# A change to a kernel

A Trainium2 kernel in raw Bass for eight cores. Each change is traced through the code before it is run; then its result is given, and at the end why.

## The inputs

From the reference program:

~~~python
kernel_name = 'mk_seq_postln_d1_jaxref_1024_c9778b'
def setup_inputs(seed: int = 0):
    np.random.seed(seed)
    _w = jnp.asarray
    def _L0_attn_setup():
        import jax, jax.numpy as jnp
        import numpy as np
        HEADS = 16
        DIM_HEAD = 64
        WINDOW = 128
        LOOK_BACKWARD = 1
        LOOK_FORWARD = 0
        THETA = 10000.0
        PAD_VALUE = -1
        def look_around(x, backward, forward, pad_value, axis):
            w = x.shape[axis]
            size = backward + forward + 1
            pads = [(0, 0)] * x.ndim
            pads[axis] = (backward, forward)
            p = jnp.pad(x, pads, constant_values=pad_value)
            segs = [jax.lax.slice_in_dim(p, s, s + w, axis=axis) for s in range(size)]
            return jnp.concatenate(segs, axis=axis + 1)
        def rotate_half(t):
            t1, t2 = jnp.split(t, 2, axis=-1)
            return jnp.concatenate([-t2, t1], axis=-1)
        key = jax.random.key(seed)
        k1, k2, k3 = jax.random.split(key, 3)
        dim = 1024
        x = jax.random.normal(k1, (4, 4096, dim), dtype=jnp.float32)
        W_qkv = jax.random.normal(k2, (dim, 3 * HEADS * DIM_HEAD), dtype=jnp.float32) * dim ** (-0.5)
        W_out = jax.random.normal(k3, (HEADS * DIM_HEAD, dim), dtype=jnp.float32) * (HEADS * DIM_HEAD) ** (-0.5)
        return {'x': x, 'W_qkv': W_qkv, 'W_out': W_out}
    _L0_attn_in = _L0_attn_setup()
    def _L0_ffn_setup():
        import jax, jax.numpy as jnp
        import numpy as np
        DIM = 1024
        HIDDEN = 3072
        SCALE = 1.0 / 127.0
        def _dequant(w_int, dtype):
            return w_int.astype(dtype) * jnp.asarray(SCALE, dtype)
        key = jax.random.key(seed)
        k_x, k_g, k_u, k_d = jax.random.split(key, 4)
        x = jax.random.normal(k_x, (4, 2048, DIM), dtype=jnp.float32)
        w_gate = jax.random.randint(k_g, (HIDDEN, DIM), -127, 128, dtype=jnp.int32)
        w_up = jax.random.randint(k_u, (HIDDEN, DIM), -127, 128, dtype=jnp.int32)
        w_down = jax.random.randint(k_d, (DIM, HIDDEN), -127, 128, dtype=jnp.int32)
        return {'x': x, 'w_gate': w_gate, 'w_up': w_up, 'w_down': w_down}
    _L0_ffn_in = _L0_ffn_setup()
    _d = {
        "L0_attn_x": _L0_attn_in["x"],
        "L0_attn_W_qkv": _L0_attn_in["W_qkv"],
        "L0_attn_W_out": _L0_attn_in["W_out"],
        "L0_ffn_w_gate": _L0_ffn_in["w_gate"],
        "L0_ffn_w_up": _L0_ffn_in["w_up"],
        "L0_ffn_w_down": _L0_ffn_in["w_down"],
    }
    _x0 = _d["L0_attn_x"]
    _d["L0_attn_x"] = jax.random.normal(jax.random.fold_in(jax.random.key(seed), 1), (16, 2048, 1024), dtype=_x0.dtype)
    del _x0
    return _d
~~~

## The kernel

This version passes the check below. Parts that the changes do not touch are left out, as marked.

~~~python
import numpy as np
import ml_dtypes
import concourse.bass as bass
import concourse.mybir as mybir
from concourse.bass_utils import run_bass_kernel_spmd
from contextlib import ExitStack
F32 = mybir.dt.float32
F16 = mybir.dt.float16
BF16 = mybir.dt.bfloat16
I32 = mybir.dt.int32
AF = mybir.ActivationFunctionType
ALU = mybir.AluOpType
NCORES = 8
B, S, D = 16, 2048, 1024
H, DH, WS = 16, 64, 128
HID = 3072
SEQ_PER_CORE = B // NCORES
TOK = SEQ_PER_CORE * S
TILE = 512
NT = TOK // TILE
TPS = NT // SEQ_PER_CORE
WPT = TILE // WS
DC = D // 128
HC = HID // 128
NPAIR = 8
NQKV = 24
LEAD = 7
ORDER = [0, 1, 2, 16, 17, 18, 19] + list(range(3, 16)) + [20, 21, 22, 23]
PLACE = {g: k for k, g in enumerate(ORDER)}
SLOT = {(22 * k) // 16: ORDER[LEAD + k] for k in range(NQKV - LEAD)}
SLOT_1 = {hc: 10 + hc for hc in range(6)}
SLOT_1.update({8 + 2 * k: 16 + k for k in range(8)})
AMONG_0 = {0: [(0, 10), (0, 11)], 1: [(0, 12)], 2: [(0, 13)], 3: [(0, 14), (0, 15)], 5: [(1, 0)], 6: [(1, 1)], 7: [(1, 2)]}
FREE_1 = [2, 2, 7, 8, 9, 10, 13, 14]
THETA = 10000.0
ESHIFT = 5.0
EPS = 1e-5
WD_AFTER = {hc: (2 * hc, 2 * hc + 2) for hc in range(12)}
QKV_BANK = [0, 1, 2, 3] + [(4, 6, 7, 5)[i % 4] for i in range(20)]
QKV_BANK_1 = [6, 7, 6, 0, 4, 0, 4, 0, 4] + [(6, 7, 5, 4)[i % 4] for i in range(15)]
QK_BANK_0 = [4, 5, 6, 7, 4, 5, 6, 7] + [6, 7] * 4
V_BANKS_0 = [4, 5, 6, 7, 0, 1, 2, 3]
D_BANK = [6, 7, 6, 7, 6, 7, 6, 7]
O_BANK = [[7, 6], [7, 6], [7, 6], [6, 7]]
def bank_of(t, i):
    if t == 0:
        return QK_BANK_0[i]
    return QKV_BANK_1[i] if t == 1 else QKV_BANK[PLACE[i]]
def gu_bank(t, hc):
    if t == NT - 1 and hc >= 2:
        return 6 if hc == 2 else 2 * ((hc - 1) % 2)
    return 2 * (hc % 2)
def slot_of(t):
    return SLOT if t else SLOT_1
def unit_of(t, u):
    if t == 0:
        return 2 * (u // 2 % 2) + u % 2, u // 4
    return u // 4, u % 4
# ... lines 59 to 82 left out
def build_core_program():
    nc = bass.Bass("TRN2", target_bir_lowering=False)
    x_fm = nc.dram_tensor("x_fm", [SEQ_PER_CORE, D, S], F32, kind="ExternalInput").ap()
    x_tm = nc.dram_tensor("x_tm", [SEQ_PER_CORE, S, D], F32, kind="ExternalInput").ap()
    wqk_d = nc.dram_tensor("wqk_d", [16, 128, 1024], F32, kind="ExternalInput").ap()
    wv_d = nc.dram_tensor("wv_d", [8, 128, 1024], F32, kind="ExternalInput").ap()
    wo_d = nc.dram_tensor("wo_d", [8, 128, 1024], F32, kind="ExternalInput").ap()
    wgu_d = nc.dram_tensor("wgu_d", [HC, 128, 2048], I32, kind="ExternalInput").ap()
    wd_d = nc.dram_tensor("wd_d", [HC, 128, 1024], I32, kind="ExternalInput").ap()
    out_tm = nc.dram_tensor("out_tm", [SEQ_PER_CORE, S, D], F32, kind="ExternalOutput").ap()
    cst = {k: nc.inline_tensor(v, "c_" + k).ap() for k, v in _host_tables().items()}
    with ExitStack() as top:
        sb = lambda name, shape, dt: top.enter_context(nc.sbuf_tensor(name, shape, dt))
# ... lines 96 to 101 left out
        wo = sb("wo", [128, 8 * 1024], F16)
        wd = sb("wd", [128, HC * 1024], BF16)
# ... lines 104 to 106 left out
        x16 = sb("x16", [128, DC * TILE], F16)
# ... lines 108 to 112 left out
        pt = [sb(f"pt{i}", [128, 1024], F16) for i in range(2)]
# ... lines 114 to 116 left out
        r1 = sb("r1", [128, 1024], F16)
# ... lines 118 to 127 left out
        ps = lambda name, shape: top.enter_context(nc.psum_tensor(name, shape, F32))
# ... lines 129 to 131 left out
        def bank(b):
            if b < 4:
                return sc[:, b * 512:(b + 1) * 512]
            if b < 6:
                return pvb[:, (b - 4) * 512:(b - 3) * 512]
            return dn[:, (b - 6) * 512:(b - 5) * 512]
        names = ["const", "tab", "ones", "x16a", "x16b", "wo", "wd", "xt0_ld2", "xt0_ld3",
                 "qk_mm", "v_mm", "s_mm", "pv_mm", "t_mm", "o_mm", "ty_mm", "g_mm", "u_mm", "d_mm",
                 "qk_ev", "v_ev", "exp", "t_ev", "ty_ev", "silu", "ln1", "rstd1", "ln2", "rstd2",
                 "rope_c", "rope_s", "rope", "mask", "rec", "nrm", "r1", "bn1", "ag1", "y", "h",
                 "r2", "bn2", "ag2", "fin", "carry"]
        names += [f"{n}{i}" for n in ("gu_ld", "qk_ld") for i in range(3)]
        names += [f"{n}{i}" for n in ("rot", "xt_ld", "out_st") for i in range(2)]
# ... lines 145 to 148 left out
        G = {n: top.enter_context(nc.semaphore("s_" + n)) for n in names}
        gu_ld = [G[f"gu_ld{i}"] for i in range(3)]
# ... lines 151 to 156 left out
        g0_ld = [G[f"g0_ld{i}"] for i in range(12)]
        wv_ld = [G[f"wv{i}"] for i in range(DC)]
        rot0 = [G[f"rot0_{i}"] for i in range(8)]
        h16 = h_sb.ap().bitcast(F16)
        q0_home = [h16[:, i * 1024:(i + 1) * 1024] for i in range(12)]
        q0_home += [gu[i // 2].ap().bitcast(F16)[:, (i % 2) * 1024:(i % 2 + 1) * 1024] for i in range(4)]
        g0_home = [wd[:, i * 2048:(i + 1) * 2048] for i in range(12)]
        spare = [y_tm.ap().bitcast(F16)[:, i * 1024:(i + 1) * 1024] for i in range(4)]
        spare += [y_fm.ap().bitcast(F16)[:, i * 1024:(i + 1) * 1024] for i in range(4)]
        spare += [r2[i // 2].ap().bitcast(F16)[:, (i % 2) * 1024:(i % 2 + 1) * 1024] for i in range(4)]
        def raw_of(t, j):
            if t == 0 and j >= 2:
                return spare[2 * j - 4]
            return spare[2 * j + 4] if t == 1 and j in (2, 3) else qraw[j % 2].ap()
        def rot_of(t, j):
            if t == 0 and j >= 2:
                return spare[2 * j - 3]
            return spare[2 * j + 5] if t == 1 and j in (2, 3) else rotb[j % 2].ap()
        def rot_done(t, j):
            if t == 0:
                return rot0[j], 64
            if t == 1:
                return (rot0[j], 128) if j in (2, 3) else (rot[j % 2], 64 * (1 if j < 2 else j // 2))
            return rot[j % 2], 64 * (3 + 4 * (t - 2) + j // 2 + 1)
        wd16 = wd.ap().bitcast(F16)
        attn0 = [wd16[:, (20 + i) * 1024:(21 + i) * 1024] for i in range(WPT)]
        pt_of = lambda t, u: wd16[:, (16 + u % 4) * 1024:(17 + u % 4) * 1024] if t == 0 and u % 4 >= 2 else pt[u % 2].ap()
        attn0_w = wd16[:, 20480:24576].rearrange("p (w c) -> p w c", w=WPT)
        gx_home = [x16.ap().bitcast(BF16)[:, i * 2048:(i + 1) * 2048] for i in range(2)]
        gx_home += [wv.ap().bitcast(BF16)[:, i * 2048:(i + 1) * 2048] for i in range(4)]
        xt0 = [gu[2].ap().bitcast(F16)[:, i * 1024:(i + 1) * 1024] for i in range(2)]
        k3 = k_sb.ap().rearrange("p (c n) -> p c n", c=DC)
        q3 = q_sb.ap().rearrange("p (c n) -> p c n", c=DC)
        y3 = y_fm.ap().rearrange("p (c n) -> p c n", c=DC)
# ... lines 191 to 197 left out
        def ty_bank(t, w):
            if t == NT - 1 and w == 2:
                return trbf_last
            return trbf[w] if t else trbf0[w]
# ... lines 202 to 204 left out
        def ring(n):
            return n if n < 24 * (NT - 1) + 9 else n - 6
        def rows_of(t, w):
            c0 = (t % TPS) * TILE + w * 128
            return t // TPS, c0, c0 + 128
        def on_tensor(e):
            def qkv(t, i):
                dst = bank(bank_of(t, i))
                if i == 0 and t:
                    e.wait_ge(G["x16a"], 16 * (t + 1))
                    e.wait_ge(G["x16b"], 16 * (t + 1))
                if t > 1 and PLACE[i] in (5, 6):
                    e.wait_ge(G["r1"], 8 * (t - 1) + PLACE[i] + 2)
                if t == 0:
                    if i < 4:
                        e.wait_ge(G["v_ev"], i + 1)
                    else:
                        e.wait_ge(G["qk_ev"], i - 3 if i < 8 else i - 1)
                elif t == 1 and i < 12:
                    if i in (3, 4):
                        e.wait_ge(G["exp"] if i == 3 else G["nrm"], 15 if i == 3 else 8)
                    elif i < 9:
                        e.wait_ge(G["qk_ev"], 15 + i if i < 3 else 16 + i - 1)
                    elif i < 11:
                        e.wait_ge(G["r1"], i - 2)
                    else:
                        e.wait_ge(G["ty_ev"], 4)
                elif t == 1 or PLACE[i] >= 8:
                    last = i - 4 if t == 1 else ORDER[PLACE[i] - 4]
                    if last < 16:
                        e.wait_ge(G["qk_ev"], 16 * t + last + 1)
                    else:
                        e.wait_ge(G["v_ev"], 8 * t + last - 15)
                if i < 16:
                    if t < 2:
                        wt = q0_home[i]
                        e.wait_ge(q0_ld[i], 16)
                    else:
                        n = 16 * (t - 2) + i
                        wt = qk[n % 3]
                        e.wait_ge(qk_ld[n % 3], 16 * (n // 3 + 1))
                    for dc in range(DC):
                        mm = e.matmul(out=dst, lhsT=wt[:, dc * 128:(dc + 1) * 128],
                                      rhs=x16[:, dc * TILE:(dc + 1) * TILE],
                                      start=(dc == 0), stop=(dc == DC - 1))
                    mm.then_inc(G["qk_mm"], 1)
                else:
                    w, half = (i - 16) // 2, i % 2
                    for dc in range(DC):
                        mm = e.matmul(out=dst, lhsT=x16[:, dc * TILE + w * 128:dc * TILE + (w + 1) * 128],
                                      rhs=wv[:, dc * 1024 + half * 512:dc * 1024 + (half + 1) * 512],
                                      start=(dc == 0), stop=(dc == DC - 1))
                    mm.then_inc(G["v_mm"], 1)
            def first_values():
                for dc in range(DC):
                    if dc == 0:
                        e.wait_ge(G["x16a"], 16)
                    elif dc == 4:
                        e.wait_ge(G["x16b"], 16)
                    e.wait_ge(wv_ld[dc], 16)
                    for b in V_BANKS_0:
# ... lines 266 to 269 left out
                        if dc == DC - 1:
                            mm.then_inc(G["v_mm"], 1)
            def scores(t, u):
                w, g = unit_of(t, u)
# ... lines 274 to 276 left out
                if t == 0 and u >= 2:
                    e.wait_ge(G["exp"], u - 1)
                if u < 2 and t:
                    e.wait_ge(G["h"], 24 * t - 1 + u)
                for pp in range(2):
                    c = 2 * g + pp
                    for blk in range(2):
                        if blk == 0 and w == 0 and t % TPS == 0:
                            continue
                        for sub in range(2):
# ... lines 287 to 289 left out
                            mm = e.matmul(out=sc[:, o0:o0 + 128],
                                          lhsT=k_sb[sub * 64:sub * 64 + 64, k0:k0 + 128],
                                          rhs=q_sb[sub * 64:sub * 64 + 64, q0:q0 + 128],
                                          start=True, stop=True)
                mm.then_inc(G["s_mm"], 1)
            def pv(t, p):
                e.wait_ge(G["mask"], 16 * t + 2 * p + 2)
                for u in (2 * p, 2 * p + 1):
                    w, g = unit_of(t, u)
                    for hh in range(4):
                        hd = 4 * g + hh
                        pc = (hh % 2) * 512 + (hh // 2) * 256
                        o0 = (u % 2) * 512 + hh * 128
                        for blk in range(2):
                            only = w == 0 and t % TPS == 0
                            if blk == 0 and only:
                                continue
                            mm = e.matmul(out=pvb[:, o0:o0 + 65],
                                          lhsT=pt_of(t, u)[:, pc + blk * 128:pc + (blk + 1) * 128],
                                          rhs=v4[:, w + blk, hd, :],
                                          start=(blk == 0 or only), stop=(blk == 1))
                mm.then_inc(G["pv_mm"], 1)
            def down(t, p, c0, c1):
                w, half = p // 2, p % 2
                if p == 0 and c0 == 0:
                    e.wait_ge(G["h"], 24 * (t + 1) - 4)
                    if t == 0:
                        e.wait_ge(G["wd"], 16 * HC)
                if p == 0 and c0 <= HC - 4 < c1:
                    late = True
# ... lines 320 to 328 left out
                if c1 == HC:
                    mm.then_inc(G["d_mm"], 1)
            def d_bank_free(t, p):
                if t == NT:
                    if p >= 2:
                        e.wait_ge(G["r2"], 8 * (t - 1) + p - 1)
                    return
                if p == 2:
                    e.wait_ge(G["r2"], 8 * (t - 1) + 1)
                elif p == 4 or p == 6:
                    e.wait_ge(G["ty_ev"], 4 * t + p // 2 - 1)
                elif p >= 3:
                    e.wait_ge(G["r1"], 8 * t + p - 2)
            def transp(t, w):
                e.wait_ge(G["nrm"], 8 * t + 2 * w + 2 if t else 7 + w // 2)
                src = attn_tm if t else attn0[w]
                dst = tr16_0[w % 2] if t == 0 else tr16
                if t == 0 and w == 0:
                    e.wait_ge(G["exp"], 15)
                for dc in range(DC):
                    mm = e.transpose(out=dst[:, dc * 128:(dc + 1) * 128],
                                     in_=src[:, dc * 128:(dc + 1) * 128], identity=id16[:])
                mm.then_inc(G["t_mm"], 1)
            def outp(t, w):
                e.wait_ge(G["t_ev"], 4 * t + w + 1)
                if t == 0 and w == 0:
                    e.wait_ge(G["wo"], 16 * 8)
                for half in range(2):
                    if t == 0:
                        if w == 0:
                            e.wait_ge(G["qk_ev"], 18 + half)
                        else:
                            e.wait_ge(G["r1"], 2 * w - 1 + half if w < 3 else 6 - half)
                    elif w == 3 and half == 0:
                        e.wait_ge(G["ty_ev"], 4 * t + (w if t < NT - 1 else 2))
                        if t == NT - 1:
                            e.wait_ge(G["r1"], 8 * t + 6)
                    elif t:
                        e.wait_ge(G["r2"], 8 * (t - 1) + (2 * w + 2 + half if w < 3 else 8))
                    for f in range(DC):
                        mm = e.matmul(out=bank(O_BANK[w][half]), lhsT=attn_fm[:, f * 128:(f + 1) * 128],
                                      rhs=wo[:, f * 1024 + half * 512:f * 1024 + (half + 1) * 512],
                                      start=(f == 0), stop=(f == DC - 1))
                    mm.then_inc(G["o_mm"], 1)
            def y_transp(t, w):
                e.wait_ge(G["y"], 4 * t + w + 1)
                if t == 0 and 0 < w < 3:
                    e.wait_ge(G["ty_ev"], w)
                dst = ty_bank(t, w)
                for dc in range(DC):
                    mm = e.transpose(out=dst[:, dc * 128:(dc + 1) * 128],
                                     in_=y_tm[:, w * 1024 + dc * 128:w * 1024 + (dc + 1) * 128],
                                     identity=idbf[:])
                mm.then_inc(G["ty_mm"], 1)
            def gate_up(t, hc, w0=0, w1=WPT):
                n = 24 * t + hc
                b0 = gu_bank(t, hc)
                if hc == 0 or w0:
                    e.wait_ge(G["ty_ev"], 4 * t + w1)
                elif hc >= 2:
                    if t == NT - 1 and hc == 2:
                        e.wait_ge(G["r1"], 8 * t + 8)
                    else:
                        e.wait_ge(G["h"], n - 2 if t == NT - 1 and hc < 5 else n - 1)
                if n < 12:
                    wt = g0_home[n]
                    e.wait_ge(g0_ld[n], 16)
                elif t == NT - 1 and 3 <= hc < 9:
                    wt = gx_home[hc - 3]
                    e.wait_ge(G[f"gx{hc - 3}"], 16)
                else:
                    r = ring(n)
                    wt = gu[r % 3]
                    e.wait_ge(gu_ld[r % 3], 16 * (r // 3 - 3))
                for part in range(2):
                    for dc in range(DC):
                        mm = e.matmul(out=bank(b0 + part)[:, w0 * 128:w1 * 128],
                                      lhsT=wt[:, part * 1024 + dc * 128:part * 1024 + (dc + 1) * 128],
                                      rhs=y_fm[:, dc * TILE + w0 * 128:dc * TILE + w1 * 128],
                                      start=(dc == 0), stop=(dc == DC - 1))
                    if w1 == WPT:
                        mm.then_inc(G["g_mm"] if part == 0 else G["u_mm"], 1)
            e.wait_ge(G["const"], 16 * 4)
            first_values()
            for i in range(10):
# ... lines 414 to 418 left out
                if p:
                    pv(0, p - 1)
                for t, i in AMONG_0.get(p, []):
                    qkv(t, i)
            transp(0, 0)
            pv(0, 7)
            qkv(1, 3)
            outp(0, 0)
            transp(0, 1)
            qkv(1, 4)
            outp(0, 1)
            transp(0, 2)
            y_transp(0, 0)
            qkv(1, 5)
            outp(0, 2)
            transp(0, 3)
            y_transp(0, 1)
            qkv(1, 6)
            outp(0, 3)
            y_transp(0, 2)
            qkv(1, 7)
            qkv(1, 8)
            y_transp(0, 3)
            qkv(1, 9)
            for hc in range(HC):
                gate_up(0, hc)
                if hc in slot_of(0):
                    qkv(1, slot_of(0)[hc])
            for t in range(1, NT + 1):
                prev = t - 1
# ... lines 449 to 511 left out
        def on_scalar(e):
            def qkv_out(t, i):
                src = bank(bank_of(t, i))
                if i < 16:
                    j = i // 2
                    e.wait_ge(G["qk_mm"], 16 * t + i + 1)
                    if i % 2 == 0 and t:
                        e.wait_ge(G["rope"], 8 * t + j - 1 if t > 1 else FREE_1[j])
                    e.copy(out=raw_of(t, j)[:, (i % 2) * 512:(i % 2 + 1) * 512], in_=src).then_inc(G["qk_ev"], 1)
                else:
                    w, half = (i - 16) // 2, i % 2
                    e.wait_ge(G["v_mm"], 8 * t + i - 15)
                    e.copy(out=v4[:, 1 + w, 8 * half:8 * half + 8, 0:64],
                           in_=src.rearrange("p (h c) -> p h c", h=8)).then_inc(G["v_ev"], 1)
            def exp(t, u):
                sb0 = (u % 2) * 1024
                e.wait_ge(G["s_mm"], 16 * t + u + 1)
                if unit_of(t, u)[0] == 0 and t % TPS == 0:
                    e.activation(out=pt_of(t, u).rearrange("p (x c) -> p x c", c=256)[:, :, 128:256],
                                 in_=sc[:, sb0:sb0 + 1024].rearrange("p (x c) -> p x c", c=256)[:, :, 128:256],
                                 func=AF.Exp, bias=consts[:, 0:1],
                                 scale=consts[:, 5:6]).then_inc(G["exp"], 1)
                else:
                    e.activation(out=pt_of(t, u), in_=sc[:, sb0:sb0 + 1024], func=AF.Exp,
                                 bias=consts[:, 0:1], scale=consts[:, 5:6]).then_inc(G["exp"], 1)
            def t_out(t, w):
                e.wait_ge(G["t_mm"], 4 * t + w + 1)
                e.copy(out=attn_fm[:], in_=tr16 if t else tr16_0[w % 2]).then_inc(G["t_ev"], 1)
            def ty_out(t, w):
                e.wait_ge(G["ty_mm"], 4 * t + w + 1)
                e.copy(out=y3[:, :, w * 128:(w + 1) * 128],
                       in_=ty_bank(t, w).rearrange("p (c n) -> p c n", c=DC)).then_inc(G["ty_ev"], 1)
            def rstd_1(t, w):
                n = 4 * t + w
                e.wait_ge(G["ag1"], n + 1)
                e.activation(out=rs1[:, 0:1], in_=ag1[:, 1:2], func=AF.Ln,
                             bias=consts[:, 3:4]).then_inc(G["ln1"], 1)
                e.wait_ge(G["ln1"], n + 1)
                e.activation(out=rs1[:, 1:2], in_=rs1[:, 0:1], func=AF.Exp,
                             scale=consts[:, 4:5]).then_inc(G["rstd1"], 1)
            def rstd_2(t, w):
                n = 4 * t + w
                e.wait_ge(G["ag2"], n + 1)
                e.activation(out=rs2[:, 0:1], in_=ag2[:, 1:2], func=AF.Ln,
                             bias=consts[:, 3:4]).then_inc(G["ln2"], 1)
                e.wait_ge(G["ln2"], n + 1)
                e.activation(out=rs2[:, 1:2], in_=rs2[:, 0:1], func=AF.Exp,
                             scale=consts[:, 4:5]).then_inc(G["rstd2"], 1)
            def silu(t, hc):
                n = 24 * t + hc
                e.wait_ge(G["g_mm"], n + 1)
                if n >= 2:
                    e.wait_ge(G["h"], n - 1)
                e.activation(out=a_sb[hc % 2], in_=bank(gu_bank(t, hc)), func=AF.Silu,
                             scale=consts[:, 1:2]).then_inc(G["silu"], 1)
            e.wait_ge(G["const"], 16 * 4)
            e.wait_ge(G["ones"], 1)
            for n, b in enumerate(V_BANKS_0):
                e.wait_ge(G["v_mm"], n + 1)
                e.copy(out=v4[:, 1 + b // 2, 8 * (b % 2):8 * (b % 2) + 8, 0:64],
                       in_=bank(b).rearrange("p (h c) -> p h c", h=8)).then_inc(G["v_ev"], 1)
            for i in range(10):
                qkv_out(0, i)
            for p in range(NPAIR):
                exp(0, 2 * p)
                exp(0, 2 * p + 1)
                for t, i in AMONG_0.get(p, []):
                    qkv_out(t, i)
            t_out(0, 0)
            qkv_out(1, 3)
            t_out(0, 1)
            qkv_out(1, 4)
            rstd_1(0, 0)
            t_out(0, 2)
            ty_out(0, 0)
            qkv_out(1, 5)
            rstd_1(0, 1)
            t_out(0, 3)
            ty_out(0, 1)
            qkv_out(1, 6)
            rstd_1(0, 2)
            ty_out(0, 2)
            qkv_out(1, 7)
            qkv_out(1, 8)
            rstd_1(0, 3)
            ty_out(0, 3)
            qkv_out(1, 9)
            for hc in range(HC):
                silu(0, hc)
                if hc in slot_of(0):
                    qkv_out(1, slot_of(0)[hc])
            for t in range(1, NT):
                nxt = t + 1 < NT
# ... lines 605 to 639 left out
        def on_vector(e):
            def rope_dst(j):
                g = j // 2
                if j % 2 == 0:
                    return k3[:, 2 * g:2 * g + 2, 128:640]
                return q3[:, 2 * g:2 * g + 2, :]
            def rope_cos(t, j):
                if j == 0:
                    e.wait_ge(G["tab"], 16 * (t + 1))
                e.wait_ge(G["qk_ev"], 16 * t + 2 * j + 2)
                e.tensor_tensor(out=rope_dst(j), in0=raw_of(t, j).rearrange("p (c n) -> p c n", c=2),
                                in1=cosb, op=ALU.mult).then_inc(G["rope_c"], 1)
            def rope_sin(t, j):
                n = 8 * t + j
                rb = rot_of(t, j).rearrange("p (c n) -> p c n", c=2)
                e.wait_ge(*rot_done(t, j))
                e.tensor_tensor(out=rb, in0=rb, in1=sinb, op=ALU.mult).then_inc(G["rope_s"], 1)
                e.wait_ge(G["rope_s"], n + 1)
                e.tensor_tensor(out=rope_dst(j), in0=rope_dst(j), in1=rb, op=ALU.add).then_inc(G["rope"], 1)
            def mask_p(t, u):
                e.wait_ge(G["exp"], 16 * t + u + 1)
                p3 = pt_of(t, u).rearrange("p (x c) -> p x c", c=256)
                if unit_of(t, u)[0] == 0 and t % TPS == 0:
                    e.tensor_tensor(out=p3[:, :, 128:256], in0=p3[:, :, 128:256], in1=maskb[:, :, 128:256],
                                    op=ALU.min).then_inc(G["mask"], 1)
                else:
                    e.tensor_tensor(out=p3, in0=p3, in1=maskb, op=ALU.min).then_inc(G["mask"], 1)
            def norm_p(t, p):
# ... lines 668 to 672 left out
                if t == 0:
                    g = p // 2
                    e.tensor_tensor(out=attn0_w[:, 2 * half:2 * half + 2, 256 * g:256 * g + 256].rearrange(
                                        "p w (h c) -> p w h c", h=4),
                                    in0=pv3[:, :, 0:64].rearrange("p (w h) c -> p w h c", w=2),
                                    in1=recb.ap().rearrange("p (w h) -> p w h", w=2).unsqueeze(3).broadcast_to(
                                        [128, 2, 4, 64]),
                                    op=ALU.mult).then_inc(G["nrm"], 1)
                    return
                e.tensor_tensor(out=attn_tm[:, half * 512:(half + 1) * 512].rearrange("p (h c) -> p h c", h=8),
                                in0=pv3[:, :, 0:64], in1=recb.ap().unsqueeze(2).broadcast_to([128, 8, 64]),
                                op=ALU.mult).then_inc(G["nrm"], 1)
            def res_1(t, w, half):
                n = 4 * t + w
                if n in (2, 3):
                    e.wait_ge(G["xt0_ld2"] if n == 2 else G["xt0_ld3"], 16)
                elif half == 0:
                    e.wait_ge(xt_ld[n % 2], 16 * max(1, n // 2))
                xw = xt0[n - 2] if n in (2, 3) else xt[n % 2]
                hs = slice(half * 512, (half + 1) * 512)
                if t == 0 and w and half == 0:
                    e.wait_ge(G["y"], n)
                e.wait_ge(G["o_mm"], 2 * n + half + 1)
                e.tensor_tensor(out=r1[:, hs], in0=bank(O_BANK[w][half]), in1=xw[:, hs],
                                op=ALU.add).then_inc(G["r1"], 1)
                e.wait_ge(G["r1"], 2 * n + half + 1)
                e.bn_stats(out=st1[:, 6 * half:6 * half + 6], in_=r1[:, hs]).then_inc(G["bn1"], 1)
                if half == 1:
                    e.wait_ge(G["bn1"], 2 * n + 2)
                    e.bn_aggr(out=ag1[:], in_=st1[:]).then_inc(G["ag1"], 1)
            def y_norm(t, w):
                n = 4 * t + w
                e.wait_ge(G["rstd1"], n + 1)
                e.tensor_scalar(out=y_tm[:, w * 1024:(w + 1) * 1024], in0=r1[:], scalar1=ag1[:, 0:1],
                                scalar2=rs1[:, 1:2], op0=ALU.subtract, op1=ALU.mult).then_inc(G["y"], 1)
# ... lines 708 to 722 left out
            def final(t, w):
                n = 4 * t + w
                e.wait_ge(G["rstd2"], n + 1)
                e.tensor_scalar(out=r2[n % 2][:], in0=r2[n % 2][:], scalar1=ag2[:, 0:1],
                                scalar2=rs2[:, 1:2], op0=ALU.subtract, op1=ALU.mult).then_inc(G["fin"], 1)
            def h_mul(t, hc):
                n = 24 * t + hc
                e.wait_ge(G["silu"], n + 1)
                e.wait_ge(G["u_mm"], n + 1)
                e.tensor_tensor(out=h_sb[:, hc * TILE:(hc + 1) * TILE], in0=a_sb[hc % 2],
                                in1=bank(gu_bank(t, hc) + 1), op=ALU.mult).then_inc(G["h"], 1)
            def carry():
                e.tensor_copy(out=k3[:, :, 0:128], in_=k3[:, :, 512:640]).then_inc(G["carry"], 1)
                e.tensor_copy(out=vhat[:, 0:1040], in_=vhat[:, 4160:5200]).then_inc(G["carry"], 1)
            def rope_among(t, hc):
                if t == 1 and hc == 1:
                    rope_sin(1, 3)
                    rope_cos(1, 4)
                if t == 1 and hc == 2:
                    rope_sin(1, 4)
                one, two = slot_of(t - 1).get(hc - 1, 0), slot_of(t - 1).get(hc - 2, 0)
                if one % 2 == 1 and one < 16:
                    rope_cos(t, one // 2)
                if two % 2 == 1 and two < 16:
                    rope_sin(t, two // 2)
            e.memset(vhat.ap().rearrange("p (x c) -> p x c", c=65)[:, :, 64:65], 1.0).then_inc(G["ones"], 1)
            for j in range(2):
                rope_cos(0, j)
# ... lines 751 to 776 left out
            norm_p(0, 7)
            for w in range(WPT):
                res_1(0, w, 0)
                res_1(0, w, 1)
                y_norm(0, w)
                rope_cos(1, w)
                if w < 3:
                    rope_sin(1, w)
            for hc in range(HC):
                h_mul(0, hc)
                rope_among(1, hc)
            for t in range(1, NT):
                nxt = t + 1 < NT
                for p in range(NPAIR):
# ... lines 791 to 824 left out
                res_2(NT - 1, p)
                if p % 2 == 1:
                    final(NT - 1, p // 2)
        def on_gpsimd(e):
            def x16_load(t, k):
                s, c0 = t // TPS, (t % TPS) * TILE
                e.dma_start(out=x16.ap().rearrange("p (c n) -> p c n", c=DC)[:, 4 * k:4 * k + 4, :],
                            in_=x_fm[s, 512 * k:512 * (k + 1), c0:c0 + TILE].rearrange(
                                "(c p) n -> p c n", p=128)).then_inc(G["x16b"] if k else G["x16a"], 16)
            def xt_load(n):
                s, a, b = rows_of(n // 4, n % 4)
                if n == 2:
                    e.dma_start(out=xt0[0], in_=x_tm[s, a:b, :]).then_inc(G["xt0_ld2"], 16)
                    return
                if n == 3:
                    e.dma_start(out=xt0[1], in_=x_tm[s, a:b, :]).then_inc(G["xt0_ld3"], 16)
                    return
                if n >= 2:
                    e.wait_ge(G["r1"], 2 * (n - 1))
                e.dma_start(out=xt[n % 2][:], in_=x_tm[s, a:b, :]).then_inc(xt_ld[n % 2], 16)
            def qk_load(t, i):
                n = 16 * (t - 2) + i
                if n >= 3:
                    e.wait_ge(G["qk_mm"], 32 + n - 2)
                e.dma_start(out=qk[n % 3][:], in_=wqk_d[i]).then_inc(qk_ld[n % 3], 16)
            def gu_load(n):
                r = ring(n)
                if n >= 15:
                    e.wait_ge(G["u_mm"], n - 8 if n > r and r < 24 * (NT - 1) + 6 else n - 2)
                elif n == 14:
                    e.wait_ge(G["r1"], 8)
                e.dma_start(out=gu[r % 3][:], in_=wgu_d[n % HC]).then_inc(gu_ld[r % 3], 16)
            def gx_load(i):
                e.dma_start(out=gx_home[i], in_=wgu_d[3 + i]).then_inc(G[f"gx{i}"], 16)
            def wd_load(i):
                e.wait_ge(G["u_mm"], i // 2 + 1)
                e.dma_start(out=wd[:, i * 1024:(i + 1) * 1024], in_=wd_d[i]).then_inc(G["wd"], 16)
            def wv_load(dc):
                e.dma_start(out=wv[:, dc * 1024:(dc + 1) * 1024], in_=wv_d[dc]).then_inc(wv_ld[dc], 16)
            def g0_loads(a, b):
                for hc in range(a, b):
                    e.dma_start(out=g0_home[hc], in_=wgu_d[hc]).then_inc(g0_ld[hc], 16)
            for k in range(2):
                x16_load(0, k)
                for dc in range(4 * k, 4 * k + 4):
                    wv_load(dc)
            for i in range(16):
                e.dma_start(out=q0_home[i], in_=wqk_d[i]).then_inc(q0_ld[i], 16)
            for w in range(WPT):
                xt_load(w)
            e.wait_ge(G["qk_mm"], 16)
            x16_load(1, 0)
            x16_load(1, 1)
            for dc in range(DC):
                e.dma_start(out=wo[:, dc * 1024:(dc + 1) * 1024], in_=wo_d[dc]).then_inc(G["wo"], 16)
            g0_loads(0, 9)
            e.wait_ge(G["pv_mm"], 8)
            g0_loads(9, 10)
            e.wait_ge(G["t_mm"], 4)
            g0_loads(10, 12)
            for hc in range(HC):
                for i in range(*WD_AFTER.get(hc, (0, 0))):
                    wd_load(i)
                if hc in (4, 5):
                    e.wait_ge(G["qk_mm"], 30 if hc == 4 else 32)
                    gu_load(8 + hc)
                elif hc == 6:
                    gu_load(14)
                elif hc >= 12 and hc + 3 < HC:
                    gu_load(hc + 3)
            for t in range(1, NT):
                nxt = t + 1 < NT
                xt_load(4 * t)
                for i in range(3):
                    gu_load(24 * t + i)
                e.wait_ge(G["s_mm"], 16 * t + 1)
                xt_load(4 * t + 1)
# ... lines 902 to 911 left out
                else:
                    e.wait_ge(G["qk_mm"], 16 * NT)
                    e.wait_ge(G["v_mm"], 8 * NT)
                    for i in range(6):
                        gx_load(i)
# ... lines 917 to 920 left out
        def on_sync(e):
            def rotate(t, j):
                e.wait_ge(G["qk_ev"], 16 * t + 2 * j + 2)
                raw, turned = raw_of(t, j), rot_of(t, j)
                done = rot_done(t, j)[0]
                for r0 in (0, 64):
                    e.dma_start(out=turned[r0:r0 + 32, :], in_=raw[r0 + 32:r0 + 64, :]).then_inc(done, 16)
                    e.dma_start(out=turned[r0 + 32:r0 + 64, :], in_=raw[r0:r0 + 32, :]).then_inc(done, 16)
            def tab_load(t):
                if t:
                    e.wait_ge(G["rope"], 8 * t)
                e.dma_start(out=cs[:], in_=cst["cs"][t % TPS]).then_inc(G["tab"], 16)
            def store(t, w):
                n = 4 * t + w
                s, a, b = rows_of(t, w)
                e.wait_ge(G["fin"], n + 1)
                e.dma_start(out=out_tm[s, a:b, :], in_=r2[n % 2][:]).then_inc(out_st[n % 2], 16)
            e.dma_start(out=consts[:], in_=cst["consts"]).then_inc(G["const"], 16)
            e.dma_start(out=mask[:], in_=cst["mask"]).then_inc(G["const"], 16)
            e.dma_start(out=id16[:], in_=cst["id16"]).then_inc(G["const"], 16)
            e.dma_start(out=idbf[:], in_=cst["idbf"]).then_inc(G["const"], 16)
            tab_load(0)
            for j in range(8):
# ... lines 944 to 966 left out
_NC_CACHE = {}
def _get_program():
    if "nc" not in _NC_CACHE:
        _NC_CACHE["nc"] = build_core_program()
    return _NC_CACHE["nc"]
# ... lines 972 to 977 left out
    wd = np.asarray(L0_ffn_w_down, dtype=np.int32)
# ... lines 979 to 1008 left out
~~~

## The check

Each version is built for the chip and then run in the instruction-level simulator with its race detector on. The run must end, and the outputs must be finite and agree with the reference within bounds. A version can fail by a data race, a semaphore race, a deadlock, NaN or inf, wrong values, a read of memory that it has not written, or a refusal by the build. The simulator fills memory that was never written with NaN and refuses most reads of bytes that still belong to an earlier tile.

## Change 1, to the kernel above

~~~diff
--- before.py
+++ after.py
@@ -28,16 +28,17 @@
 ORDER = [0, 1, 2, 16, 17, 18, 19] + list(range(3, 16)) + [20, 21, 22, 23]
 PLACE = {g: k for k, g in enumerate(ORDER)}
 SLOT = {(22 * k) // 16: ORDER[LEAD + k] for k in range(NQKV - LEAD)}
-SLOT_1 = {hc: 10 + hc for hc in range(6)}
-SLOT_1.update({8 + 2 * k: 16 + k for k in range(8)})
-AMONG_0 = {0: [(0, 10), (0, 11)], 1: [(0, 12)], 2: [(0, 13)], 3: [(0, 14), (0, 15)], 5: [(1, 0)], 6: [(1, 1)], 7: [(1, 2)]}
+ORDER_1 = list(range(12)) + [16, 17, 12, 13, 14, 15] + list(range(18, 24))
+PLACE_1 = {g: k for k, g in enumerate(ORDER_1)}
+SLOT_1 = {hc: ORDER_1[12 + hc] for hc in range(12)}
+AMONG_0 = {0: [(0, 10), (0, 11)], 1: [(0, 12)], 2: [(0, 13)], 3: [(0, 14), (0, 15)],
+           4: [(1, 0)], 5: [(1, 1)], 6: [(1, 2)], 7: [(1, 3)]}
 FREE_1 = [2, 2, 7, 8, 9, 10, 13, 14]
 THETA = 10000.0
 ESHIFT = 5.0
 EPS = 1e-5
-WD_AFTER = {hc: (2 * hc, 2 * hc + 2) for hc in range(12)}
 QKV_BANK = [0, 1, 2, 3] + [(4, 6, 7, 5)[i % 4] for i in range(20)]
-QKV_BANK_1 = [6, 7, 6, 0, 4, 0, 4, 0, 4] + [(6, 7, 5, 4)[i % 4] for i in range(15)]
+QKV_BANK_1 = [6, 7, 6, 7, 0, 4, 0, 4, 0, 4, 6, 7, 5, 4] + [(6, 7, 5, 4)[i % 4] for i in range(10)]
 QK_BANK_0 = [4, 5, 6, 7, 4, 5, 6, 7] + [6, 7] * 4
 V_BANKS_0 = [4, 5, 6, 7, 0, 1, 2, 3]
 D_BANK = [6, 7, 6, 7, 6, 7, 6, 7]
@@ -45,7 +46,7 @@
 def bank_of(t, i):
     if t == 0:
         return QK_BANK_0[i]
-    return QKV_BANK_1[i] if t == 1 else QKV_BANK[PLACE[i]]
+    return QKV_BANK_1[PLACE_1[i]] if t == 1 else QKV_BANK[PLACE[i]]
 def gu_bank(t, hc):
     if t == NT - 1 and hc >= 2:
         return 6 if hc == 2 else 2 * ((hc - 1) % 2)
@@ -160,7 +161,7 @@
         h16 = h_sb.ap().bitcast(F16)
         q0_home = [h16[:, i * 1024:(i + 1) * 1024] for i in range(12)]
         q0_home += [gu[i // 2].ap().bitcast(F16)[:, (i % 2) * 1024:(i % 2 + 1) * 1024] for i in range(4)]
-        g0_home = [wd[:, i * 2048:(i + 1) * 2048] for i in range(12)]
+        g0_home = [wd[:, i * 2048:(i + 1) * 2048] for i in range(10)]
         spare = [y_tm.ap().bitcast(F16)[:, i * 1024:(i + 1) * 1024] for i in range(4)]
         spare += [y_fm.ap().bitcast(F16)[:, i * 1024:(i + 1) * 1024] for i in range(4)]
         spare += [r2[i // 2].ap().bitcast(F16)[:, (i % 2) * 1024:(i % 2 + 1) * 1024] for i in range(4)]
@@ -179,9 +180,11 @@
                 return (rot0[j], 128) if j in (2, 3) else (rot[j % 2], 64 * (1 if j < 2 else j // 2))
             return rot[j % 2], 64 * (3 + 4 * (t - 2) + j // 2 + 1)
         wd16 = wd.ap().bitcast(F16)
-        attn0 = [wd16[:, (20 + i) * 1024:(21 + i) * 1024] for i in range(WPT)]
-        pt_of = lambda t, u: wd16[:, (16 + u % 4) * 1024:(17 + u % 4) * 1024] if t == 0 and u % 4 >= 2 else pt[u % 2].ap()
-        attn0_w = wd16[:, 20480:24576].rearrange("p (w c) -> p w c", w=WPT)
+        attn0 = [wd16[:, (16 + i) * 1024:(17 + i) * 1024] for i in range(WPT)]
+        pt_of = lambda t, u: wd16[:, (12 + u % 4) * 1024:(13 + u % 4) * 1024] if t == 0 and u % 4 >= 2 else pt[u % 2].ap()
+        attn0_w = wd16[:, 16384:20480].rearrange("p (w c) -> p w c", w=WPT)
+        x1_16 = wd16[:, 20480:24576]
+        x_of = lambda t: x1_16 if t == 1 else x16.ap()
         gx_home = [x16.ap().bitcast(BF16)[:, i * 2048:(i + 1) * 2048] for i in range(2)]
         gx_home += [wv.ap().bitcast(BF16)[:, i * 2048:(i + 1) * 2048] for i in range(4)]
         xt0 = [gu[2].ap().bitcast(F16)[:, i * 1024:(i + 1) * 1024] for i in range(2)]
@@ -220,21 +223,25 @@
                         e.wait_ge(G["v_ev"], i + 1)
                     else:
                         e.wait_ge(G["qk_ev"], i - 3 if i < 8 else i - 1)
-                elif t == 1 and i < 12:
-                    if i in (3, 4):
-                        e.wait_ge(G["exp"] if i == 3 else G["nrm"], 15 if i == 3 else 8)
-                    elif i < 9:
-                        e.wait_ge(G["qk_ev"], 15 + i if i < 3 else 16 + i - 1)
-                    elif i < 11:
-                        e.wait_ge(G["r1"], i - 2)
+                elif t == 1 and PLACE_1[i] < 14:
+                    k = PLACE_1[i]
+                    if k in (4, 5):
+                        e.wait_ge(G["exp"] if k == 4 else G["nrm"], 15 if k == 4 else 8)
+                    elif k < 10:
+                        e.wait_ge(G["qk_ev"], 15 + k)
+                    elif k < 12:
+                        e.wait_ge(G["r1"], k - 3)
+                    elif k == 12:
+                        e.wait_ge(G["ty_ev"], 4)
                     else:
-                        e.wait_ge(G["ty_ev"], 4)
+                        e.wait_ge(G["qk_ev"], 26)
                 elif t == 1 or PLACE[i] >= 8:
-                    last = i - 4 if t == 1 else ORDER[PLACE[i] - 4]
+                    last = ORDER_1[PLACE_1[i] - 4] if t == 1 else ORDER[PLACE[i] - 4]
                     if last < 16:
                         e.wait_ge(G["qk_ev"], 16 * t + last + 1)
                     else:
                         e.wait_ge(G["v_ev"], 8 * t + last - 15)
+                xs = x_of(t)
                 if i < 16:
                     if t < 2:
                         wt = q0_home[i]
@@ -245,13 +252,13 @@
                         e.wait_ge(qk_ld[n % 3], 16 * (n // 3 + 1))
                     for dc in range(DC):
                         mm = e.matmul(out=dst, lhsT=wt[:, dc * 128:(dc + 1) * 128],
-                                      rhs=x16[:, dc * TILE:(dc + 1) * TILE],
+                                      rhs=xs[:, dc * TILE:(dc + 1) * TILE],
                                       start=(dc == 0), stop=(dc == DC - 1))
                     mm.then_inc(G["qk_mm"], 1)
                 else:
                     w, half = (i - 16) // 2, i % 2
                     for dc in range(DC):
-                        mm = e.matmul(out=dst, lhsT=x16[:, dc * TILE + w * 128:dc * TILE + (w + 1) * 128],
+                        mm = e.matmul(out=dst, lhsT=xs[:, dc * TILE + w * 128:dc * TILE + (w + 1) * 128],
                                       rhs=wv[:, dc * 1024 + half * 512:dc * 1024 + (half + 1) * 512],
                                       start=(dc == 0), stop=(dc == DC - 1))
                     mm.then_inc(G["v_mm"], 1)
@@ -356,7 +363,7 @@
                 for half in range(2):
                     if t == 0:
                         if w == 0:
-                            e.wait_ge(G["qk_ev"], 18 + half)
+                            e.wait_ge(G["qk_ev"], 20 - half)
                         else:
                             e.wait_ge(G["r1"], 2 * w - 1 + half if w < 3 else 6 - half)
                     elif w == 3 and half == 0:
@@ -390,7 +397,7 @@
                         e.wait_ge(G["r1"], 8 * t + 8)
                     else:
                         e.wait_ge(G["h"], n - 2 if t == NT - 1 and hc < 5 else n - 1)
-                if n < 12:
+                if n < 10:
                     wt = g0_home[n]
                     e.wait_ge(g0_ld[n], 16)
                 elif t == NT - 1 and 3 <= hc < 9:
@@ -399,7 +406,7 @@
                 else:
                     r = ring(n)
                     wt = gu[r % 3]
-                    e.wait_ge(gu_ld[r % 3], 16 * (r // 3 - 3))
+                    e.wait_ge(gu_ld[r % 3], 16 * ((r - 10) // 3 + 1))
                 for part in range(2):
                     for dc in range(DC):
                         mm = e.matmul(out=bank(b0 + part)[:, w0 * 128:w1 * 128],
@@ -422,24 +429,25 @@
                     qkv(t, i)
             transp(0, 0)
             pv(0, 7)
-            qkv(1, 3)
+            qkv(1, 4)
             outp(0, 0)
             transp(0, 1)
-            qkv(1, 4)
+            qkv(1, 5)
             outp(0, 1)
             transp(0, 2)
             y_transp(0, 0)
-            qkv(1, 5)
+            qkv(1, 6)
             outp(0, 2)
             transp(0, 3)
             y_transp(0, 1)
-            qkv(1, 6)
+            qkv(1, 7)
             outp(0, 3)
             y_transp(0, 2)
-            qkv(1, 7)
             qkv(1, 8)
+            qkv(1, 9)
+            qkv(1, 10)
             y_transp(0, 3)
-            qkv(1, 9)
+            qkv(1, 11)
             for hc in range(HC):
                 gate_up(0, hc)
                 if hc in slot_of(0):
@@ -578,24 +586,25 @@
                 for t, i in AMONG_0.get(p, []):
                     qkv_out(t, i)
             t_out(0, 0)
-            qkv_out(1, 3)
+            qkv_out(1, 4)
             t_out(0, 1)
-            qkv_out(1, 4)
+            qkv_out(1, 5)
             rstd_1(0, 0)
             t_out(0, 2)
             ty_out(0, 0)
-            qkv_out(1, 5)
+            qkv_out(1, 6)
             rstd_1(0, 1)
             t_out(0, 3)
             ty_out(0, 1)
-            qkv_out(1, 6)
+            qkv_out(1, 7)
             rstd_1(0, 2)
             ty_out(0, 2)
-            qkv_out(1, 7)
             qkv_out(1, 8)
+            qkv_out(1, 9)
             rstd_1(0, 3)
+            qkv_out(1, 10)
             ty_out(0, 3)
-            qkv_out(1, 9)
+            qkv_out(1, 11)
             for hc in range(HC):
                 silu(0, hc)
                 if hc in slot_of(0):
@@ -735,11 +744,11 @@
                 e.tensor_copy(out=k3[:, :, 0:128], in_=k3[:, :, 512:640]).then_inc(G["carry"], 1)
                 e.tensor_copy(out=vhat[:, 0:1040], in_=vhat[:, 4160:5200]).then_inc(G["carry"], 1)
             def rope_among(t, hc):
+                if t == 1 and hc == 0:
+                    rope_sin(1, 4)
+                    rope_cos(1, 5)
                 if t == 1 and hc == 1:
-                    rope_sin(1, 3)
-                    rope_cos(1, 4)
-                if t == 1 and hc == 2:
-                    rope_sin(1, 4)
+                    rope_sin(1, 5)
                 one, two = slot_of(t - 1).get(hc - 1, 0), slot_of(t - 1).get(hc - 2, 0)
                 if one % 2 == 1 and one < 16:
                     rope_cos(t, one // 2)
@@ -780,8 +789,8 @@
                 res_1(0, w, 1)
                 y_norm(0, w)
                 rope_cos(1, w)
-                if w < 3:
-                    rope_sin(1, w)
+                rope_sin(1, w)
+            rope_cos(1, 4)
             for hc in range(HC):
                 h_mul(0, hc)
                 rope_among(1, hc)
@@ -828,7 +837,7 @@
         def on_gpsimd(e):
             def x16_load(t, k):
                 s, c0 = t // TPS, (t % TPS) * TILE
-                e.dma_start(out=x16.ap().rearrange("p (c n) -> p c n", c=DC)[:, 4 * k:4 * k + 4, :],
+                e.dma_start(out=x_of(t).rearrange("p (c n) -> p c n", c=DC)[:, 4 * k:4 * k + 4, :],
                             in_=x_fm[s, 512 * k:512 * (k + 1), c0:c0 + TILE].rearrange(
                                 "(c p) n -> p c n", p=128)).then_inc(G["x16b"] if k else G["x16a"], 16)
             def xt_load(n):
@@ -849,10 +858,12 @@
                 e.dma_start(out=qk[n % 3][:], in_=wqk_d[i]).then_inc(qk_ld[n % 3], 16)
             def gu_load(n):
                 r = ring(n)
-                if n >= 15:
+                if n >= 13:
                     e.wait_ge(G["u_mm"], n - 8 if n > r and r < 24 * (NT - 1) + 6 else n - 2)
-                elif n == 14:
+                elif n == 11:
                     e.wait_ge(G["r1"], 8)
+                else:
+                    e.wait_ge(G["qk_mm"], 32)
                 e.dma_start(out=gu[r % 3][:], in_=wgu_d[n % HC]).then_inc(gu_ld[r % 3], 16)
             def gx_load(i):
                 e.dma_start(out=gx_home[i], in_=wgu_d[3 + i]).then_inc(G[f"gx{i}"], 16)
@@ -870,28 +881,30 @@
                     wv_load(dc)
             for i in range(16):
                 e.dma_start(out=q0_home[i], in_=wqk_d[i]).then_inc(q0_ld[i], 16)
+            x16_load(1, 0)
+            x16_load(1, 1)
             for w in range(WPT):
                 xt_load(w)
-            e.wait_ge(G["qk_mm"], 16)
-            x16_load(1, 0)
-            x16_load(1, 1)
             for dc in range(DC):
                 e.dma_start(out=wo[:, dc * 1024:(dc + 1) * 1024], in_=wo_d[dc]).then_inc(G["wo"], 16)
-            g0_loads(0, 9)
+            g0_loads(0, 7)
             e.wait_ge(G["pv_mm"], 8)
-            g0_loads(9, 10)
+            g0_loads(7, 8)
             e.wait_ge(G["t_mm"], 4)
-            g0_loads(10, 12)
+            g0_loads(8, 10)
             for hc in range(HC):
-                for i in range(*WD_AFTER.get(hc, (0, 0))):
-                    wd_load(i)
-                if hc in (4, 5):
-                    e.wait_ge(G["qk_mm"], 30 if hc == 4 else 32)
-                    gu_load(8 + hc)
-                elif hc == 6:
-                    gu_load(14)
-                elif hc >= 12 and hc + 3 < HC:
+                if hc < 10:
+                    wd_load(2 * hc)
+                    wd_load(2 * hc + 1)
+                if hc == 5:
+                    for n in range(10, 13):
+                        gu_load(n)
+                elif 10 <= hc < HC - 3:
                     gu_load(hc + 3)
+                if hc == 12:
+                    e.wait_ge(G["v_mm"], 16)
+                    for i in range(20, HC):
+                        e.dma_start(out=wd[:, i * 1024:(i + 1) * 1024], in_=wd_d[i]).then_inc(G["wd"], 16)
             for t in range(1, NT):
                 nxt = t + 1 < NT
                 xt_load(4 * t)
~~~

### Trace

1. Hunks in order.
- Constants: `ORDER_1`, `PLACE_1`, new `SLOT_1`, `AMONG_0` gains one tile-1 projection, `WD_AFTER` goes, `QKV_BANK_1` is indexed by place.
- `bank_of`: place lookup for t=1.
- `g0_home`: 12 homes become 10.
- `attn0`, `pt_of`, `attn0_w` move down; `x1_16` is wd16[20480:24576], with `x_of(t)`.
- TensorE `qkv`: new waits for t=1, operand `xs`.
- `outp`, `gate_up`: qk_ev 20/19, n<10, new `gu_ld` count.
- TensorE and ScalarE sequences: tile-1 projections renumbered.
- VectorE: ropes moved earlier.
- GpSimd: `x16_load` targets `x_of(t)`, `gu_load` waits change, `x16_load(1, k)` moves ahead of `xt_load` and loses `wait_ge(G["qk_mm"], 16)`; g0, gu and wd loads are rescheduled.

2. Place tables. SLOT_1 runs hc 0..11 = 16, 17, 12, 13, 14, 15, 18, ..., 23. Places 0..3 come from AMONG_0, and 4..11 from the straight-line section. Every one of 24 projections is issued once, and `qkv_out` follows the same order.

3. Banks for t=1. Places 0..3 use 6,7,6,7; 4..9 use 0,4,0,4,0,4; 10..13 use 6,7,5,4; place 14 onward repeats 6,7,5,4. Does each reuse wait for its evacuation? Place 3 waits qk_ev 18, which is i=1 from bank 7. Place 6 waits 21 (i=4, bank 0). Place 9 waits 24 (i=7, bank 4). Places 10 and 11 wait r1 7 and 8, and `O_BANK[3]` = [6,7] makes these the right reads. Place 13 waits qk_ev 26, which is i=9 in bank 4. Place 14 (i=12) looks back to ORDER_1[10]=10 and waits 27, bank 6. `outp(0,0)` half 0 takes bank 7 and waits 20 (i=3); half 1 takes bank 6 and waits 19 (i=2). These close. The bank views of `tr16_0` and `trbf0` are left out.

4. Space inside wd, in 2-byte columns. Homes 0..9 cover 0..20480. The pt slots for u%4 = 2,3 are 14336..16384 = home 7, loaded after pv_mm 8. attn0 is 16384..20480 = homes 8 and 9, loaded after t_mm 4. x1_16 needs 8*512 = 4096 columns and has exactly 20480..24576; no printed earlier access touches it. wd rows 20..23 overwrite it after v_mm 16. The last value projection i=23 is issued after all qk ones, and matmuls complete in program order, so all x1_16 readers are done. `wd_load(i)` for i<20 waits u_mm i//2+1, the reader of home i//2. Closed.

5. gu ring. First loads are 10, 11, 12 in gu[1], gu[2], gu[0]. Loads 10 and 12 wait qk_mm 32, so q0_home 12..15 are finished; load 11 waits r1 8, so xt0 has been read. Load 13 waits u_mm 11. Counts: r=10 gives 1, r=12 gives 1, r=13 gives 2, r=23 gives 5 (11,14,17,20,23), r=24 gives 5 (12,15,18,21,24), r=25 gives 6. Loads 13..23 come from hc 10..20. The counts agree.

6. Deadlock around the moved ropes? `rope_sin(1,3)` after y_norm(0,3) needs the rotation after qk_ev 24, i.e. `qkv_out(1,7)`, which ScalarE issues before `rstd_1(0,2)`. `rope_cos(1,4)` needs 26, `qkv_out(1,9)`, before `rstd_1(0,3)`. `qkv_out(1,8)` wants rope 9 and `qkv_out(1,10)` wants rope 10; these are rope_sin(1,0) and (1,1), already issued before the w=2 and w=3 work. Place 10 needs r1 7, issued by VectorE before y_norm(0,3). At hc 0, `rope_cos(1,5)` needs 28, evacuated before silu 0. rope_among then sees 13 at hc 4 and 15 at hc 6. No cycle appears in the printed lines.

7. h_sb holds q0_home 0..11 (12*1024 = 24*512 columns). h_mul(0,0) waits u_mm 1, issued after qkv(1,11). Readers 12..15 use gu[0], gu[1], preserved until qk_mm 32. No overlap.

8. Semaphores of the early x load. The GpSimd stream is now `x16_load(0,0)`, four wv loads, `x16_load(0,1)`, four wv loads, sixteen q0 loads, then `x16_load(1, 0)` and `x16_load(1, 1)`. Each x16_load ends `.then_inc(G["x16b"] if k else G["x16a"], 16)`. Is load (1,0) ordered after x16a has reached 16? None of the printed lines between them waits: `wv_load` is one dma_start, and the q0 loop is one dma_start per trip. The removed `wait_ge(G["qk_mm"], 16)` was the only link: sixteen tile-0 projections imply that TensorE passed both x16 waits.

9. The waiter is `e.wait_ge(G["x16a"], 16)` in `first_values`, then `e.wait_ge(G["x16b"], 16)` at dc 4. Two DMAs now add 16 each to x16a with no wait between. The Trainium skill's DMA page says that up to 16 engines finish independently, each adding 1, and that two DMAs in flight on one semaphore can fill a count before the first has fully landed. Queue order does not repair that: DMAs on one queue are not ordered in completion.

10. Could the destinations being disjoint save it? No: the memory write of x1_16 is harmless, but the count of 16 may be made of increments from load (1,0) while part of x16 is still unwritten. x16b has the same shape. Is the other wait sound? `qkv(1,0)` wants 32, the total of both loads, so that one is sound. Later x16 loads are in left-out lines.

11. Comparison with other shared counters: wo is only awaited at 128 and const at 64, both full totals. The wv and q0 loads have a semaphore each; xt0_ld2 and xt0_ld3 are separate from xt_ld. gu loads wait for a consumer before reusing a counter. Only x16a and x16b now have an intermediate threshold with a second increment free to arrive.

12. Ranking. Banks, wd regions, ring counts and engine order close on the printed lines. The unordered second increments on x16a and x16b against the first waits at 16 exist from the first TensorE work, and precede anything else. The resulting early read of x16 would follow from the same lack of order, but the semaphore is where it is met. The forecast is a semaphore race.

Verdict before the run: it fails with a semaphore race (chance of passing: 7 in 100).

### Result

The version failed with a semaphore race.

~~~text
SemaphoreRace: Pool (I-14306) increments semaphore 103:s_x16a from 16 to 32 and is not ordered after PE (I-46)'s wait for it >= 16, which can be met by Pool (I-14280) (incremented it to 16) and also by this update: on hardware the wait may pass after either.
~~~

## Trying a fix

Steps 8 to 10 found it: I-14280 is the Pool load taking `s_x16a` to 16, I-14306 the one taking it to 32, and I-46 the wait in `first_values`. Pool must see each first load land before adding again; `x16b` needs the same.

~~~diff
--- before.py
+++ after.py
@@ -882,5 +882,7 @@
             for i in range(16):
                 e.dma_start(out=q0_home[i], in_=wqk_d[i]).then_inc(q0_ld[i], 16)
+            e.wait_ge(G["x16a"], 16)
             x16_load(1, 0)
+            e.wait_ge(G["x16b"], 16)
             x16_load(1, 1)
             for w in range(WPT):
~~~

Each second increment now follows the increments that the TensorE wait for 16 counted, so that wait can be met only by the first load. Totals stay at 32 for `qkv(1, 0)`. The new Pool waits depend only on loads already issued, so they add no cycle, and `x16_load(1, k)` still comes before `xt_load` without `qk_mm`. The remaining risk is a second fault in the rescheduled loads, ropes or left-out lines; the printed counts close. Chance of passing: 84 in 100.

The patched version passed the check.

The run confirms that Pool's two waits together remove the reported race on `s_x16a` and leave none on `s_x16b`, which the message did not name and which is read from the code; the version passed in the simulator and was not run on a chip. One correction: "Pool must see each first load land" is too strong, since a counter pair for tile 1 would also do. Given up is some overlap: `x16_load(1, 0)` now waits for tile 0's `x16a`, and `x16_load(1, 1)` and all later Pool work wait for its `x16b` too. Neither wait was tested alone.

## Why change 1 failed

For a wait for at least a count, an uncounted increment is safe when it is ordered after the wait, or after the increments which that wait counted; here it was ordered after neither. Before the change, `qk_mm` 16 gave the first order, since PE had passed both waits by then. On a chip, the DMA engines that share a transfer finish independently (the Trainium skill's DMA page), so PE could read unfinished `x16` (not run).

The trace in hindsight. The forecast was right. Step 8 decided it by listing the Pool stream and finding only the deleted `qk_mm` wait as a link; step 9 paired it with the wait for 16. Recounted and agreeing: qk_ev 18, 21, 24, 26 and 27, the `gu_ld` counts 1, 1, 2, 5, 5 and 6 for r = 10, 12, 13, 23, 24 and 25, and the wd columns. The patched version's pass bears out steps 3 to 7 for the simulator only, including the `tr16_0` and `trbf0` views that step 3 left open. The later `x16` loads that step 10 left open are on left-out lines; the run reported no race there.

To carry over. When a DMA is hoisted past a wait so it can prefetch into a new buffer, check its completion semaphore as well as its bytes: if an earlier load on that semaphore is awaited at a lower count, the new increment needs to be ordered after that wait or after the increments it counted, or it needs its own semaphore.
